# A change to a kernel

A Trainium2 kernel in raw Bass. Each change is traced through the code before it is run; then its result is given, and at the end why.

## The inputs

From the reference program:

~~~python
kernel_name = 'mk_lm_tower_d1_tok_ids256_r4_10e1e6'
~~~

The reference program's inputs, by name, type and shape:

~~~text
x: int32 [16, 512]
itok_BS_0_23: int32 [16, 512]
itok_BS_0_11: int32 [16, 512]
itok_BS_0_30: int32 [16, 512]
L0_tok_hw: float32 [4, 3]
L0_tok_ph: float32 [4, 3]
L0_tok_W1: float32 [24, 128]
L0_tok_b1: float32 [128]
L0_tok_W2: float32 [128, 64]
L0_tok_b2: float32 [64]
L0_tok_gamma: float32 [64]
L0_tok_beta: float32 [64]
L0_tok_Wres: float32 [24, 64]
L0_tok_bres: float32 [64]
L0_attn_Wq: float32 [512, 64]
L0_attn_Wk: float32 [64, 64]
L0_attn_Wv: float32 [64, 64]
L0_attn_Wo: float32 [64, 512]
L0_ffn_router_w1: float32 [64, 32]
L0_ffn_router_b1: float32 [32]
L0_ffn_router_w2: float32 [32, 6]
L0_ffn_router_b2: float32 [6]
L0_ffn_expert_w1: float32 [6, 64, 64]
L0_ffn_expert_b1: float32 [6, 64]
L0_ffn_expert_w2: float32 [6, 64, 64]
L0_ffn_expert_b2: float32 [6, 64]
L0_ffn_expert_w3: float32 [6, 64, 64]
L0_ffn_expert_b3: float32 [6, 64]
~~~

## The kernel

This version passes the check below. Parts that the changes do not touch are left out, as marked.

~~~python
import math
from contextlib import ExitStack
import numpy as np
import concourse.bass as bass
from concourse import mybir
B, S, C = 16, 512, 64
HEADS, KD = 8, 64
NE = 6
EP = NE // 2
HARM, PERIODS = 3, (7.0, 24.0, 12.0, 1.0)
FD = 2 * HARM * len(PERIODS)
FR = FD + 1
PAIRS = B // 2
TOK = 2 * S
HP = 2 * HEADS
HH = HP // 2
SLOTS = 4 * HP
PV_AT, MT_AT, TURN_AT = 13, 19, 22
GROUPS = 4
GCOL = B * S // GROUPS
LN_EPS = 1e-5
SCORE_SCALE = float(np.float32(1.0) / np.sqrt(KD // HEADS).astype(np.float32))
LAYOUT, WIDTH = {}, 0
for _name, _w in (("wv", 128), ("rw1", 128), ("e1", EP * 128), ("fourier", 7), ("wq", HEADS * 128),
                  ("wk", 128), ("wo", 4 * C), ("w1", 128), ("wres", 128), ("w2", C), ("gamma", C),
                  ("beta", C), ("rw2", NE), ("rb1", 1), ("e1b", EP), ("e2", EP * 128), ("e2b", EP),
                  ("e3", EP * 128), ("e3b", NE * C), ("ident", 128), ("rank", NE)):
    LAYOUT[_name] = (WIDTH, WIDTH + _w)
    WIDTH += _w
SPLIT = LAYOUT["e1"][1]
EARLY = LAYOUT["wq"][0]
P_H1, P_TOK, P_LNA, P_LNA2, P_LNB, P_LNB2 = (0, 2), (4, 6), 7, 10, 18, 21
P_T, P_V = (25, 27), (29, 31)
F_FIN, F_LN, F_LN2, F_T, F_R, F_L = 16, 17, 21, (25, 27), (29, 31), 33
F_GATE = 35
F_H1 = {(0, 0): 35, (0, 1): 36, (0, 2): 38, (1, 0): 43, (1, 1): 45, (1, 2): 46}
F_H2 = {(0, 0): 39, (0, 1): 41, (0, 2): 42, (1, 0): 48, (1, 1): 49, (1, 2): 51}
F_Y = (44, 46, 48, 50, 53, 55, 57, 59)
def tower(nc, ids, consts, out):
    F32, F32R, I32 = mybir.dt.float32, mybir.dt.float32r, mybir.dt.int32
    ALU, ACT, AX = mybir.AluOpType, mybir.ActivationFunctionType, mybir.AxisListType
    feat_dram = nc.dram_tensor("feat_scratch", (GROUPS, FR, GCOL), F32, kind="Internal").ap()
    ctx = ExitStack()
    with ctx:
        def sb(name, shape, dt=F32):
            return ctx.enter_context(nc.sbuf_tensor(name, shape, dt))
        def pb(name):
            return ctx.enter_context(nc.psum_tensor(name, [128, 512], F32))
        def sem(name):
            return ctx.enter_context(nc.semaphore(name))
        cst = sb("cst", [128, WIDTH])
        def k(name):
            return cst[:, LAYOUT[name][0]:LAYOUT[name][1]]
# ... lines 54 to 73 left out
        woz = sb("woz", [128, 2, 8, C])
        mt = sb("mt", [128, S])
        m = sb("m", [128, 2, 2, 4, HEADS, C])
        flat = m[:, :, :, :, :, :].rearrange("q a b j n c -> q (a b j n c)")
# ... lines 78 to 80 left out
        x2 = sb("x2", [128, 8, 2, C])
        xh = sb("xh", [128, TOK], F32R)
        xl = sb("xl", [128, TOK], F32R)
        rh = sb("rh", [128, TOK])
        gt = sb("gt", [128, 9, 8, NE])
        gs = sb("gs", [128, 10, 8])
        e1t = sb("e1t", [128, EP, S])
        e2t = sb("e2t", [128, EP, TOK])
        y = sb("y", [128, 2, NE, C])
# ... lines 90 to 92 left out
        m_bank, g_bank, r_bank, f_bank = pb("m_bank"), pb("g_bank"), pb("r_bank"), pb("f_bank")
# ... lines 94 to 97 left out
        (score, maxed, expd, rzd, wozd, pvd, mtd, turned_ps, mevd, gps, ghi, glo) = [
            sem(x) for x in ("score", "maxed", "expd", "rzd", "wozd", "pvd", "mtd", "turned_ps", "mevd", "gps", "ghi", "glo")]
        (h1_ps, h1_sb, tok_ps, tok_sb, h_sb, t_ps, kh_sb, kl_sb, v_ps, v_sb) = [
            sem(x) for x in ("h1_ps", "h1_sb", "tok_ps", "tok_sb", "h_sb", "t_ps", "kh_sb", "kl_sb", "v_ps", "v_sb")]
        ln_dve = [sem(f"ln_dve{n}") for n in range(3)]
        ln_pool = [sem(f"ln_pool{n}") for n in range(3)]
        (fin_ps, hatt_sb, x2t_ps, xh_sb, xl_sb, rh_ps, rh_sb, l_ps, gate, gate_act) = [
            sem(x) for x in ("fin_ps", "hatt_sb", "x2t_ps", "xh_sb", "xl_sb", "rh_ps", "rh_sb", "l_ps", "gate", "gate_act")]
        (e1_ps, e1_sb, e2_ps, e2_sb, y_ps, y_sb, y_pool, gated) = [
            sem(x) for x in ("e1_ps", "e1_sb", "e2_ps", "e2_sb", "y_ps", "y_sb", "y_pool", "gated")]
        LN_DVE, LN_POOL = 4, (6, 5, 5)
        GATE = 22
        def wait(eng, s, value):
            if isinstance(value, int) and value <= 0:
                return
            eng.wait_ge(s, value)
        block = ctx.enter_context(nc.Block())
        @block.sync
        def _(sp):
            sp.dma_start(ids_sb[:, :], ids).then_inc(load_ids, 16)
            sp.dma_start(cst[:, 0:EARLY], consts[:, 0:EARLY]).then_inc(load_cst, 16)
            sp.dma_start(cst[:, EARLY:], consts[:, EARLY:]).then_inc(load_cst2, 16)
            sp.wait_ge(feats, 1)
            for q in range(GROUPS):
                sp.dma_start(feat_dram[q, :, :], ang[32 * q:32 * q + FR, :]).then_inc(stored, 16)
            sp.wait_ge(stored, 16 * GROUPS)
            sp.wait_ge(feat_zero, 1)
            def fetch(i, grp, half):
                wait(sp, tok_ps, 2 * i)
                sp.dma_start(feat[0:FR, :], feat_dram[grp, :, half * TOK:(half + 1) * TOK]).then_inc(feat_in, 16)
            def store(i):
                sp.wait_ge(y_pool, 40 * i + 40)
                for b2 in range(2):
                    dst = out[2 * i + b2, :, :].rearrange("(h d) c -> d h c", d=KD)
                    sp.dma_start(dst, o[64 * b2:64 * b2 + 64, :, :]).then_inc(stored, 16)
            fetch(0, 0, 0)
            fetch(1, 0, 1)
            fetch(2, 1, 0)
            with sp.Fori(1, PAIRS - 3, 2) as i:
                fetch(i + 2, (i + 1) // 2, 1)
                store(i - 1)
                fetch(i + 3, (i + 3) // 2, 0)
                store(i)
            fetch(PAIRS - 1, GROUPS - 1, 1)
            for n in range(PAIRS - 4, PAIRS):
                store(n)
            sp.wait_ge(stored, 16 * GROUPS + 32 * PAIRS)
        @block.tensor
        def _(pe):
            wsl = {"wv": wsp[:, LAYOUT["wv"][0]:LAYOUT["wv"][1]],
                   "rw1": wsp[:, LAYOUT["rw1"][0]:LAYOUT["rw1"][1]],
                   "e1": wsp[:, LAYOUT["e1"][0]:LAYOUT["e1"][1]]}
            def both(dst, weights, high, low):
                pe.matmul(dst, weights, high, start=True, stop=False)
                return pe.matmul(dst, weights, low, start=False, stop=True)
            def scores(i, par, c):
                n, mm = c // 4, c % 4
                if mm == 0:
                    pe.wait_ge(glo, HP * i + n + 1)
                wait(pe, expd, SLOTS * i + c - 3)
                both(s_bank[mm][:, :], g[:, n % 2, mm * 128:(mm + 1) * 128],
                     kh[:, par, n // HEADS, :], kl[:, par, n // HEADS, :]).then_inc(score, 1)
            def queries(i, par, n):
                wait(pe, glo, HP * i + n)
                if n % 2 == 1:
                    wait(pe, mevd, HH * i + (n - 5) // 2)
                if n == 0:
                    wait(pe, kl_sb, 4 * i + 4)
                both(g_bank[:, :], qk[:, n % HEADS, :], kh[:, par, n // HEADS, :],
                     kl[:, par, n // HEADS, :]).then_inc(gps, 1)
            def pv(i, a, mm):
                if mm == 0:
                    pe.wait_ge(wozd, 2 * (HH * i + a) + 2)
                    wait(pe, mtd, HH * i + a)
                for hh in range(2):
                    last = pe.matmul(m_bank[64 * hh:64 * hh + 64, :], woz[:, a % 2, 4 * hh + mm, :],
                                     p[:, 8 * (a % 2) + 4 * hh + mm, :], start=(mm == 0), stop=(mm == 3))
                last.then_inc(pvd, 1)
            def turn(i, a, latest):
                pe.wait_ge(mtd, HH * i + a + 1)
                pe.wait_ge(glo, latest)
                for jj in range(4):
                    last = pe.transpose(g_bank[:, jj * 128:(jj + 1) * 128], mt[:, jj * 128:(jj + 1) * 128], k("ident"))
                last.then_inc(turned_ps, 1)
            def prep(kk, par, slot):
                for c in range(2):
                    if slot == P_H1[c]:
                        if c == 0:
                            pe.wait_ge(feat_in, 16 * kk + 16)
                        else:
                            pe.wait_ge(h1_sb, 2 * kk + 1)
                        pe.matmul(r_bank[:, :], k("w1"), feat[:, c * S:(c + 1) * S], start=True,
                                  stop=True).then_inc(h1_ps, 1)
                    if slot == P_TOK[c]:
                        pe.wait_ge(h1_sb, 2 * kk + 2)
                        if c:
                            pe.wait_ge(tok_sb, 2 * kk + 1)
                        for t in range(4):
                            cols = slice((4 * c + t) * 128, (4 * c + t + 1) * 128)
                            pe.matmul(r_bank[:, t * 128:(t + 1) * 128], feat[:, cols], k("wres"), start=True,
                                      stop=False, skip_group_check=True)
                            last = pe.matmul(r_bank[:, t * 128:t * 128 + C], h1t[:, cols], k("w2"), start=False,
                                             stop=True, skip_group_check=True)
                        last.then_inc(tok_ps, 1)
                    if slot == P_T[c]:
                        if c == 0:
                            pe.wait_ge(ln_pool[1], 5 * kk + 5)
                        else:
                            pe.wait_ge(kl_sb, 4 * kk + 2)
                        for t in range(4):
                            src = xn[:, 4 * c + t, :, :].rearrange("q a c -> q (a c)")
                            last = pe.transpose(r_bank[:, t * 128:(t + 1) * 128], src, k("ident"))
                        last.then_inc(t_ps, 1)
                    if slot == P_V[c]:
                        if c == 0:
                            pe.wait_ge(kl_sb, 4 * kk + 4)
                        else:
                            pe.wait_ge(v_sb, 4 * kk + 2)
                        def by_value_row(x):
                            return x[:, par, c, :].rearrange("q (a b) -> q b a", a=8)
                        both(r_bank[:, :], wsl["wv"], by_value_row(kh), by_value_row(kl)).then_inc(v_ps, 1)
            def ffn(i, par, slot):
                if slot == F_FIN:
                    pe.wait_ge(mevd, HH * i + HH)
                    for jj in range(4):
                        for b2 in range(2):
                            last = pe.matmul(f_bank[64 * b2:64 * b2 + 64, :], v[:, par, b2, jj, :],
                                             m[:, par, b2, jj, :, :], start=(jj == 0), stop=(jj == 3))
                    last.then_inc(fin_ps, 1)
                for c in range(2):
                    if slot == F_T[c]:
                        if c == 0:
                            pe.wait_ge(ln_pool[2], 5 * i + 5)
                        else:
                            pe.wait_ge(xl_sb, 2 * i + 1)
                        for t in range(4):
                            src = x2[:, 4 * c + t, :, :].rearrange("q a c -> q (a c)")
                            last = pe.transpose(f_bank[:, t * 128:(t + 1) * 128], src, k("ident"))
                        last.then_inc(x2t_ps, 1)
                    if slot == F_R[c]:
                        pe.wait_ge(xl_sb, 2 * i + 2)
                        if c:
                            pe.wait_ge(rh_sb, 2 * i + 1)
                        both(f_bank[:, :], wsl["rw1"], xh[:, c * S:(c + 1) * S],
                             xl[:, c * S:(c + 1) * S]).then_inc(rh_ps, 1)
                if slot == F_L:
                    pe.wait_ge(rh_sb, 2 * i + 2)
                    for t in range(8):
                        last = pe.matmul(f_bank[:, t * NE:(t + 1) * NE], rh[:, t * 128:(t + 1) * 128], k("rw2"),
                                         start=True, stop=True)
                    last.then_inc(l_ps, 1)
                for c in range(2):
                    for e in range(EP):
                        if slot == F_H1[c, e]:
                            if c == 0 and e == 0:
                                pe.wait_ge(gate, GATE * i + 2)
                            elif e:
                                pe.wait_ge(e1_sb, 6 * i + 3 * c + e)
                            else:
                                pe.wait_ge(e2_sb, 6 * i + 3)
                            both(f_bank[:, :], wsl["e1"][:, e * 128:(e + 1) * 128], xh[:, c * S:(c + 1) * S],
                                 xl[:, c * S:(c + 1) * S]).then_inc(e1_ps, 1)
                        if slot == F_H2[c, e]:
                            if e == 0:
                                pe.wait_ge(e1_sb, 6 * i + 3 * c + 3)
                            else:
                                pe.wait_ge(e2_sb, 6 * i + 3 * c + e)
                            pe.matmul(f_bank[:, :], k("e2")[:, e * 128:(e + 1) * 128], e1t[:, e, :], start=True,
                                      stop=True).then_inc(e2_ps, 1)
            def ffn_out(i, slot, prepped):
                for t in range(8):
                    if slot == F_Y[t]:
                        if t == 0:
                            if prepped:
                                pe.wait_ge(v_sb, 4 * (i + 2) + 4)
                            else:
                                wait(pe, y_sb, 8 * i)
                        else:
                            pe.wait_ge(y_sb, 8 * i + t)
                        if t % 4 == 0:
                            pe.wait_ge(e2_sb, 6 * i + 3 * (t // 4) + 3)
                        for e in range(EP):
                            last = pe.matmul(r_bank[:, e * 128:(e + 1) * 128], e2t[:, e, t * 128:(t + 1) * 128],
                                             k("e3")[:, e * 128:(e + 1) * 128], start=True, stop=True)
                        last.then_inc(y_ps, 1)
            def body(i, par, prev, nxt):
                for slot in range(SLOTS):
                    scores(i, par, slot)
                    if slot % 4 == 0 and (slot + 4 < SLOTS or nxt):
                        if slot + 4 < SLOTS:
                            queries(i, par, slot // 4 + 1)
                        else:
                            queries(i + 1, 1 - par, 0)
                    if slot % 2 == PV_AT % 2:
                        if slot >= PV_AT:
                            pv(i, (slot - PV_AT) // 8, (SLOTS + slot - PV_AT) % 8 // 2)
                        elif prev:
                            pv(i - 1, (SLOTS + slot - PV_AT) // 8, (SLOTS + slot - PV_AT) % 8 // 2)
                    if slot % 8 == TURN_AT % 8:
                        latest = HP * i + min(slot // 4 + 2, HP + nxt)
                        if slot >= TURN_AT:
                            turn(i, (slot - TURN_AT) // 8, latest)
                        elif prev:
                            turn(i - 1, (SLOTS + slot - TURN_AT) // 8, latest)
                    if nxt:
                        prep(i + 1, 1 - par, slot)
                    if prev:
                        ffn(i - 1, 1 - par, slot)
                        ffn_out(i - 1, slot, nxt)
            pe.wait_ge(load_cst, 16)
            pe.wait_ge(load_cst2, 16)
            for n in range(HEADS):
                pe.matmul(s_bank[n // 4][:, (n % 4) * 128:(n % 4 + 1) * 128], k("wq")[:, n * 128:(n + 1) * 128],
                          k("wk"), start=True, stop=True).then_inc(qk_ps, 1)
            pe.wait_ge(wsplit, 2)
            for slot in range(P_V[1] + 1):
                prep(0, 0, slot)
            pe.wait_ge(qk_lo, 2)
            queries(0, 0, 0)
            body(0, 0, False, True)
            with pe.Fori(1, PAIRS - 1, 2) as i:
                body(i, 1, True, True)
                body(i + 1, 0, True, True)
            body(PAIRS - 1, 1, True, False)
            for slot in range(SLOTS):
                if slot < PV_AT and slot % 2 == PV_AT % 2:
                    pv(PAIRS - 1, (SLOTS + slot - PV_AT) // 8, (SLOTS + slot - PV_AT) % 8 // 2)
                if slot < TURN_AT and slot % 8 == TURN_AT % 8:
                    turn(PAIRS - 1, (SLOTS + slot - TURN_AT) // 8, HP * PAIRS)
                ffn(PAIRS - 1, 1, slot)
                ffn_out(PAIRS - 1, slot, False)
        @block.scalar
        def _(act):
            def exps(i, c):
                act.wait_ge(maxed, SLOTS * i + c + 1)
                wait(act, pvd, 4 * (HH * i + c // 8 - 2) + c % 4 + 1)
                nc.scalar.activation(p[:, c % 16, :], s_bank[c % 4][:, :], ACT.Exp, bias=nmax[:, c % 16:c % 16 + 1],
                                     accum_out=z[:, c // 8 % 2, c % 8:c % 8 + 1]).then_inc(expd, 1)
            def queries_high(i, n):
                act.wait_ge(gps, HP * i + n + 1)
                nc.scalar.copy(g[:, n % 2, :], g_bank[:, :]).then_inc(ghi, 1)
            def copy_mt(i, a):
                act.wait_ge(pvd, 4 * (HH * i + a) + 4)
                nc.scalar.copy(mt[:, :], m_bank[:, :]).then_inc(mtd, 1)
            def copy_m(i, par, a):
                act.wait_ge(turned_ps, HH * i + a + 1)
                nc.scalar.copy(m[:, par, a // 4, :, 2 * (a % 4):2 * (a % 4) + 2, :].rearrange("q j n c -> q j (n c)"),
                               g_bank[:, :].rearrange("q (j c) -> q j c", j=4)).then_inc(mevd, 1)
            def head_pairs(i, par, slot, inner, prev):
                if slot % 8 == MT_AT % 8:
                    if slot >= MT_AT:
                        if inner:
                            copy_mt(i, (slot - MT_AT) // 8)
                    elif prev:
                        copy_mt(i - 1, (SLOTS + slot - MT_AT) // 8)
                if slot % 8 == TURN_AT % 8:
                    if slot >= TURN_AT:
                        if inner:
                            copy_m(i, par, (slot - TURN_AT) // 8)
                    elif prev:
                        copy_m(i - 1, 1 - par, (SLOTS + slot - TURN_AT) // 8)
            def prep(kk, par, slot):
                for c in range(2):
                    if slot == P_H1[c]:
                        act.wait_ge(h1_ps, 2 * kk + c + 1)
                        nc.scalar.activation(h1t[:, c * S:(c + 1) * S], r_bank[:, :], ACT.Relu).then_inc(h1_sb, 1)
                    if slot == P_T[c]:
                        act.wait_ge(t_ps, 2 * kk + c + 1)
                        for b2 in range(2):
                            nc.scalar.copy(keys(kh, par, b2, c), turned(b2)).then_inc(kh_sb, 1)
                    if slot == P_V[c]:
                        act.wait_ge(v_ps, 2 * kk + c + 1)
                        src = r_bank[:, :].rearrange("q (a b d) -> q a b d", b=2, d=C)
                        nc.scalar.copy(v[0:64, par, c, :, :], src[0:64, :, 0, :]).then_inc(v_sb, 1)
                        nc.scalar.copy(v[64:128, par, c, :, :], src[64:128, :, 1, :]).then_inc(v_sb, 1)
            def ffn(i, slot):
                for c in range(2):
                    if slot == F_T[c]:
                        act.wait_ge(x2t_ps, 2 * i + c + 1)
                        nc.scalar.copy(xh[:, c * S:(c + 1) * S], f_bank[:, :]).then_inc(xh_sb, 1)
                    if slot == F_R[c]:
                        act.wait_ge(rh_ps, 2 * i + c + 1)
                        nc.scalar.activation(rh[:, c * S:(c + 1) * S], f_bank[:, :], ACT.Relu,
                                             bias=k("rb1")).then_inc(rh_sb, 1)
                    for e in range(EP):
                        if slot == F_H1[c, e]:
                            act.wait_ge(e1_ps, 6 * i + 3 * c + e + 1)
                            nc.scalar.activation(e1t[:, e, :], f_bank[:, :], ACT.Relu,
                                                 bias=k("e1b")[:, e:e + 1]).then_inc(e1_sb, 1)
                if slot == F_GATE:
                    act.wait_ge(gate, GATE * i + 2)
                    nc.scalar.activation(gt[:, 1, :, :], gt[:, 0, :, :], ACT.Exp).then_inc(gate_act, 1)
                if slot == F_GATE + 5:
                    act.wait_ge(gate, GATE * i + 16)
                    nc.scalar.activation(gs[:, 7, :], gs[:, 6, :], ACT.Exp).then_inc(gate_act, 1)
            def body(i, par, prev, nxt):
                for slot in range(SLOTS):
                    exps(i, slot)
                    if slot % 4 == 0:
                        if slot + 4 < SLOTS:
                            queries_high(i, slot // 4 + 1)
                        elif nxt:
                            queries_high(i + 1, 0)
                    head_pairs(i, par, slot, True, prev)
                    if nxt:
                        prep(i + 1, 1 - par, slot)
                    if prev:
                        ffn(i - 1, slot)
            def keys(t, par, b2, c):
                return t[:, par, b2, :].rearrange("q (d hh) -> q d hh", d=8)[:, :, 32 * c:32 * c + 32].rearrange(
                    "q d (h e) -> q d h e", h=4)
            def turned(b2):
                return r_bank[:, :].rearrange("q (h b e d) -> q b d h e", h=4, b=2, e=8)[:, b2, :, :, :]
            act.wait_ge(angle, 9)
            nc.scalar.activation(turns[:, :], ang[:, :], ACT.Sin).then_inc(sine, 1)
            for q in range(2):
                act.wait_ge(qk_ps, 4 * q + 4)
                nc.scalar.activation(qk[:, 4 * q:4 * q + 4, :], s_bank[q][:, :].rearrange("q (n c) -> q n c", n=4),
                                     ACT.Copy, scale=SCORE_SCALE).then_inc(qk_hi, 1)
            for slot in range(P_V[1] + 2):
                prep(0, 0, slot)
            queries_high(0, 0)
            body(0, 0, False, True)
            with act.Fori(1, PAIRS - 1, 2) as i:
                body(i, 1, True, True)
                body(i + 1, 0, True, True)
            body(PAIRS - 1, 1, True, False)
            for slot in range(SLOTS):
                head_pairs(PAIRS, 0, slot, False, True)
                ffn(PAIRS - 1, slot)
        @block.vector
        def _(dve):
            def maxima(i, c):
                dve.wait_ge(score, SLOTS * i + c + 1)
                nc.vector.tensor_reduce(nmax[:, c % 16:c % 16 + 1], s_bank[c % 4][:, :], AX.X, ALU.max,
                                        negate=True).then_inc(maxed, 1)
            def queries_low(i, n):
                dve.wait_ge(ghi, HP * i + n + 1)
                nc.vector.tensor_tensor(g[64:128, n % 2, :], g_bank[64:128, :], g[64:128, n % 2, :].bitcast(F32),
                                        ALU.subtract).then_inc(glo, 1)
            def recip_sums(i, a):
                dve.wait_ge(expd, SLOTS * i + 8 * a + 8)
                nc.vector.reciprocal(rz[:, a % 2, :], z[:, a % 2, :]).then_inc(rzd, 1)
            def mean(n, i, x):
                nc.vector.tensor_reduce(st[n][:, 0, :], x, AX.X, ALU.add).then_inc(ln_dve[n], 1)
                dve.wait_ge(ln_dve[n], LN_DVE * i + 1)
                nc.vector.tensor_scalar(st[n][:, 1, :], st[n][:, 0, :], -1.0 / C, None,
                                        ALU.mult).then_inc(ln_dve[n], 1)
            def rstd(n, i):
                dve.wait_ge(ln_pool[n], LN_POOL[n] * i + 2)
                nc.vector.tensor_reduce(st[n][:, 2, :], sq[n][:, :, :], AX.X, ALU.add).then_inc(ln_dve[n], 1)
                dve.wait_ge(ln_dve[n], LN_DVE * i + 3)
                nc.vector.tensor_scalar(st[n][:, 3, :], st[n][:, 2, :], 1.0 / C, LN_EPS, ALU.mult,
                                        ALU.add).then_inc(ln_dve[n], 1)
            def keys(t, par, b2, c):
                return t[:, par, b2, :].rearrange("q (d hh) -> q d hh", d=8)[:, :, 32 * c:32 * c + 32].rearrange(
                    "q d (h e) -> q d h e", h=4)
            def turned(b2):
                return r_bank[:, :].rearrange("q (h b e d) -> q b d h e", h=4, b=2, e=8)[:, b2, :, :, :]
            def prep(kk, par, slot):
                for c in range(2):
                    if slot == P_TOK[c]:
                        dve.wait_ge(tok_ps, 2 * kk + c + 1)
                        nc.vector.tensor_copy(tok[:, 4 * c:4 * c + 4, :],
                                              r_bank[:, :].rearrange("q (t c) -> q t c", t=4)).then_inc(tok_sb, 1)
                    if slot == P_T[c]:
                        for b2 in range(2):
                            dve.wait_ge(kh_sb, 4 * kk + 2 * c + 2)
                            nc.vector.tensor_tensor(keys(kl, par, b2, c), turned(b2),
                                                    keys(kh, par, b2, c).bitcast(F32),
                                                    ALU.subtract).then_inc(kl_sb, 1)
                if slot == P_LNA:
                    dve.wait_ge(tok_sb, 2 * kk + 2)
                    mean(0, kk, tok[:, :, 0:C])
                if slot == P_LNA2:
                    rstd(0, kk)
                if slot == P_LNB:
                    dve.wait_ge(ln_pool[0], 6 * kk + 6)
                    nc.vector.scalar_tensor_tensor(out=h[:, par, :, :], in0=tok[:, :, C:], scalar=0.1,
                                                   in1=xc[0][:, :, :], op0=ALU.mult, op1=ALU.add).then_inc(h_sb, 1)
                    dve.wait_ge(h_sb, kk + 1)
                    mean(1, kk, h[:, par, :, :])
                if slot == P_LNB2:
                    rstd(1, kk)
            def bcast(x):
                return x.unsqueeze(2).to_broadcast([128, 8, NE])
            def gating(i, part):
                base = GATE * i
                def done(n, ins):
                    ins.then_inc(gate, 1)
                def after(n):
                    dve.wait_ge(gate, base + n)
                rank = k("rank").unsqueeze(1).to_broadcast([128, 8, NE])
                logits = f_bank[:, 0:8 * NE].rearrange("q (t e) -> q t e", t=8)
                G, V = (lambda n: gt[:, n, :, :]), (lambda n: gs[:, n, :])
                tt, red = nc.vector.tensor_tensor, nc.vector.tensor_reduce
                if part == 0:
                    dve.wait_ge(l_ps, i + 1)
# ... lines 496 to 530 left out
                if part == 5:
                    after(15)
                    done(17, tt(G(7), G(6), bcast(V(8)), ALU.is_equal))
                    dve.wait_ge(gate_act, 2 * i + 2)
                    done(18, nc.vector.tensor_scalar(V(9), V(7), 1.0, None, ALU.add))
                    after(18)
                    done(19, nc.vector.reciprocal(V(0), V(9)))
                    after(19)
                    done(20, tt(V(1), V(7), V(0), ALU.mult))
                if part == 6:
                    after(20)
                    tt(G(0), G(4), bcast(V(0)), ALU.mult).then_inc(gate, 1)
                    tt(G(1), G(7), bcast(V(1)), ALU.mult).then_inc(gate, 1)
                    after(22)
                    tt(G(8), G(0), G(1), ALU.add).then_inc(gated, 1)
            def ffn(i, par, slot):
                if slot == F_LN:
                    dve.wait_ge(fin_ps, i + 1)
                    nc.vector.tensor_tensor(hatt[:, :, :], h[:, par, :, :],
                                            f_bank[:, :].rearrange("q (t c) -> q t c", t=8),
                                            ALU.add).then_inc(hatt_sb, 1)
                    dve.wait_ge(hatt_sb, i + 1)
                    mean(2, i, hatt[:, :, :])
                if slot == F_LN2:
                    rstd(2, i)
                for c in range(2):
                    if slot == F_T[c]:
                        dve.wait_ge(xh_sb, 2 * i + c + 1)
                        nc.vector.tensor_tensor(xl[:, c * S:(c + 1) * S], f_bank[:, :],
                                                xh[:, c * S:(c + 1) * S].bitcast(F32),
                                                ALU.subtract).then_inc(xl_sb, 1)
                    for e in range(EP):
                        if slot == F_H2[c, e]:
                            dve.wait_ge(e2_ps, 6 * i + 3 * c + e + 1)
                            nc.vector.tensor_scalar(e2t[:, e, c * S:(c + 1) * S], f_bank[:, :],
                                                    k("e2b")[:, e:e + 1], 0.0, ALU.add, ALU.max).then_inc(e2_sb, 1)
                if slot == F_L + 1:
                    gating(i, 0)
                for part in range(1, 7):
                    if slot == F_GATE + part + (part > 4):
                        gating(i, part)
                for t in range(8):
                    if slot == F_Y[t]:
                        dve.wait_ge(y_ps, 8 * i + t + 1)
                        if t >= 2:
                            dve.wait_ge(y_pool, 40 * i + 5 * t - 5)
                        nc.vector.tensor_tensor(y[:, t % 2, :, :].rearrange("q e c -> q (e c)"), r_bank[:, 0:NE * C],
                                                k("e3b"), ALU.add).then_inc(y_sb, 1)
            def body(i, par, prev, nxt):
                for slot in range(SLOTS):
                    maxima(i, slot)
                    if slot % 4 == 1:
                        if slot + 4 < SLOTS:
                            queries_low(i, slot // 4 + 1)
                        elif nxt:
                            queries_low(i + 1, 0)
                    if slot % 8 == 1:
                        if slot >= 8:
                            recip_sums(i, slot // 8 - 1)
                        elif prev:
                            recip_sums(i - 1, HH - 1)
                    if nxt:
                        prep(i + 1, 1 - par, slot)
                    if prev:
                        ffn(i - 1, 1 - par, slot)
            def four(n):
                return cst[:, LAYOUT["fourier"][0] + n:LAYOUT["fourier"][0] + n + 1]
            period, harm, phase, quarter, shift, amp, one = (four(n) for n in range(7))
            two_pi = float(np.float32(2.0 * math.pi))
# ... lines 600 to 606 left out
            A, T = ang[:, :], turns[:, :]
            ts, stt = nc.vector.tensor_scalar, nc.vector.scalar_tensor_tensor
            nc.vector.memset(feat[:, :], 0.0).then_inc(feat_zero, 1)
            nc.vector.reciprocal(per_turn[:, :], period).then_inc(inverse, 1)
            dve.wait_ge(inverse, 1)
            ts(A, ids_sb[:, :], two_pi, per_turn[:, 0:1], ALU.mult, ALU.mult).then_inc(angle, 1)
# ... lines 613 to 624 left out
            ts(A, A, -pi, None, ALU.max).then_inc(angle, 1)
            nc.vector.tensor_copy(wsp[:, :], cst[:, 0:SPLIT]).then_inc(wsplit, 1)
            dve.wait_ge(wsplit, 1)
            nc.vector.tensor_tensor(wsp[64:128, :], cst[64:128, 0:SPLIT], wsp[64:128, :].bitcast(F32),
                                    ALU.subtract).then_inc(wsplit, 1)
            dve.wait_ge(sine, 1)
            ts(A, T, amp, one, ALU.mult, ALU.add).then_inc(feats, 1)
            for q in range(2):
                dve.wait_ge(qk_hi, q + 1)
                stt(out=qk[64:128, 4 * q:4 * q + 4, :].rearrange("q n c -> q (n c)"), in0=s_bank[q][64:128, :],
                    scalar=SCORE_SCALE, in1=qk[64:128, 4 * q:4 * q + 4, :].rearrange("q n c -> q (n c)").bitcast(F32),
                    op0=ALU.mult, op1=ALU.subtract).then_inc(qk_lo, 1)
            for slot in range(P_V[1] + 2):
                prep(0, 0, slot)
            queries_low(0, 0)
            body(0, 0, False, True)
            with dve.Fori(1, PAIRS - 1, 2) as i:
                body(i, 1, True, True)
                body(i + 1, 0, True, True)
            body(PAIRS - 1, 1, True, False)
            for slot in range(SLOTS):
                if slot == 1:
                    recip_sums(PAIRS - 1, HH - 1)
                ffn(PAIRS - 1, 1, slot)
        @block.gpsimd
        def _(pool):
            def over_sums(i, a):
                pool.wait_ge(rzd, HH * i + a + 1)
                for hh in range(2):
                    nc.gpsimd.tensor_tensor(woz[:, a % 2, 4 * hh:4 * hh + 4, :],
                                            k("wo").rearrange("q (m c) -> q m c", m=4),
                                            rz[:, a % 2, 4 * hh:4 * hh + 4].unsqueeze(2).to_broadcast([128, 4, C]),
                                            ALU.mult).then_inc(wozd, 1)
            def wide(x):
                return x.unsqueeze(2).to_broadcast([128, 8, C])
            def centre(n, i, x):
                pool.wait_ge(ln_dve[n], LN_DVE * i + 2)
                nc.gpsimd.tensor_tensor(xc[n][:, :, :], x, wide(st[n][:, 1, :]), ALU.add).then_inc(ln_pool[n], 1)
                pool.wait_ge(ln_pool[n], LN_POOL[n] * i + 1)
                nc.gpsimd.tensor_tensor(sq[n][:, :, :], xc[n][:, :, :], xc[n][:, :, :],
                                        ALU.mult).then_inc(ln_pool[n], 1)
            def normalise(n, i, *dsts):
                pool.wait_ge(ln_dve[n], LN_DVE * i + 4)
                nc.gpsimd.tensor_tensor(st[n][:, 4, :], st[n][:, 3, :], power[:, :], ALU.pow).then_inc(ln_pool[n], 1)
                pool.wait_ge(ln_pool[n], LN_POOL[n] * i + 3)
                for dst in dsts:
                    nc.gpsimd.tensor_tensor(dst, xc[n][:, :, :], wide(st[n][:, 4, :]),
                                            ALU.mult).then_inc(ln_pool[n], 1)
            def prep(kk, par, slot):
                if slot == P_LNA:
                    centre(0, kk, tok[:, :, 0:C])
                if slot == P_LNA2:
                    normalise(0, kk, xc[0][:, :, :])
                    pool.wait_ge(ln_pool[0], 6 * kk + 4)
                    for n, (w, op) in enumerate((("gamma", ALU.mult), ("beta", ALU.add))):
                        nc.gpsimd.tensor_tensor(xc[0][:, :, :], xc[0][:, :, :],
                                                k(w).unsqueeze(1).to_broadcast([128, 8, C]), op).then_inc(ln_pool[0], 1)
                        if n == 0:
                            pool.wait_ge(ln_pool[0], 6 * kk + 5)
                if slot == P_LNB:
                    centre(1, kk, h[:, par, :, :])
                if slot == P_LNB2:
                    normalise(1, kk, xn[:, :, 0, :], xn[:, :, 1, :])
            def ffn(i, slot):
                if slot == F_LN:
                    centre(2, i, hatt[:, :, :])
                if slot == F_LN2:
                    normalise(2, i, x2[:, :, 0, :], x2[:, :, 1, :])
                for t in range(8):
                    if slot == F_Y[t]:
                        base = 40 * i + 5 * t
                        if t == 0:
                            pool.wait_ge(gated, i + 1)
                            pool.wait_ge(stored, 16 * GROUPS + 32 * i)
                        pool.wait_ge(y_sb, 8 * i + t + 1)
                        yt, s2 = y[:, t % 2, :, :], ys[:, t % 2, :, :]
                        tt = nc.gpsimd.tensor_tensor
                        tt(yt, yt, gt[:, 8, t, :].unsqueeze(2).to_broadcast([128, NE, C]),
                           ALU.mult).then_inc(y_pool, 1)
                        pool.wait_ge(y_pool, base + 1)
                        tt(s2[:, 0:3, :], yt[:, 0:3, :], yt[:, 3:6, :], ALU.add).then_inc(y_pool, 1)
                        pool.wait_ge(y_pool, base + 2)
                        tt(s2[:, 3, :], s2[:, 0, :], s2[:, 1, :], ALU.add).then_inc(y_pool, 1)
                        tt(s2[:, 2, :], s2[:, 2, :], hatt[:, t, :], ALU.add).then_inc(y_pool, 1)
                        pool.wait_ge(y_pool, base + 4)
                        tt(o[:, t, :], s2[:, 2, :], s2[:, 3, :], ALU.add).then_inc(y_pool, 1)
            def body(i, par, prev, nxt):
                for slot in range(SLOTS):
                    if slot % 8 == 1:
                        if slot >= 8:
                            over_sums(i, slot // 8 - 1)
                        elif prev:
                            over_sums(i - 1, HH - 1)
                    if nxt:
                        prep(i + 1, 1 - par, slot)
                    if prev:
                        ffn(i - 1, slot)
# ... lines 722 to 735 left out
def laid_out(x):
    w = {n[3:]: np.asarray(a) for n, a in x.items() if n.startswith("L0_")}
    def rows(a):
        a = np.asarray(a, np.float32)
        a = a.reshape(a.shape[0], -1)
        return np.concatenate([a, np.zeros((128 - a.shape[0], a.shape[1]), np.float32)], 0)
    def every_row(a):
        return np.repeat(a.reshape(1, -1), 128, 0)
    def diagonal(a):
        d = np.zeros((EP, 2, a.shape[1], 2, a.shape[2]), np.float32)
        for e in range(2):
            d[:, e, :, e, :] = a[e::2]
        return d.transpose(1, 2, 0, 3, 4).reshape(2 * a.shape[1], -1)
    def cols(a):
        return a.reshape(EP, 2 * C).T
    parts = {}
    parts["wv"] = np.tile(w["attn_Wv"].T, (2, 2))
    r1 = np.tile(w["ffn_router_w1"], (2, 1))
    parts["rw1"] = np.concatenate([r1, np.zeros((128, 128 - r1.shape[1]), np.float32)], 1)
    parts["e1"] = np.tile(w["ffn_expert_w1"].transpose(1, 0, 2).reshape(C, -1), (2, 1))
    wq = w["attn_Wq"].reshape(HEADS, KD, C).transpose(1, 0, 2)
    parts["wq"] = rows(np.concatenate([wq, wq], 2))
    parts["wk"] = rows(np.tile(w["attn_Wk"], (1, 2)))
# ... lines 759 to 779 left out
    f[:FD, 1] = np.tile(np.repeat(np.arange(1, HARM + 1, dtype=np.float32), 2), n)
    f[:FD, 2] = np.repeat(w["tok_ph"].reshape(-1), 2)
    f[:FD, 3] = np.tile(np.array([0.0, 0.25], np.float32), n * HARM)
    f[:FD, 4] = np.tile(np.array([0.0, math.pi / 2], np.float32), n * HARM)
    f[:FD, 5] = np.repeat(w["tok_hw"].reshape(-1), 2)
    f[FD, 6] = 1.0
    parts["fourier"] = np.tile(f, (GROUPS, 1))
# ... lines 787 to 794 left out
def kernel(**inputs):
    import concourse.bacc as bacc
    from concourse.bass_utils import run_bass_kernel_spmd
    ids, consts = laid_out(inputs)
    nc = bacc.Bacc("TRN2", target_bir_lowering=False, num_devices=1)
    ids_d = nc.dram_tensor("ids", ids.shape, mybir.dt.from_np(ids.dtype), kind="ExternalInput").ap()
    cst_d = nc.dram_tensor("consts", consts.shape, mybir.dt.float32, kind="ExternalInput").ap()
    out_d = nc.dram_tensor("tower_out", (B, S, C), mybir.dt.float32, kind="ExternalOutput").ap()
    tower(nc, ids_d, cst_d, out_d)
    r = run_bass_kernel_spmd(nc, [{"ids": ids, "consts": consts}], core_ids=[0])
    return r.results[0]["tower_out"]
~~~

## The check

Each version is built for the chip and then run in the instruction-level simulator with its race detector on. The run must end, and the outputs must be finite and agree with the reference within bounds. A version can fail by a data race, a semaphore race, a deadlock, NaN or inf, wrong values, a read of memory that it has not written, or a refusal by the build. The simulator fills memory that was never written with NaN and refuses most reads of bytes that still belong to an earlier tile.

## Change 1, to the kernel above

~~~diff
--- before.py
+++ after.py
@@ -15,7 +15,7 @@
 HP = 2 * HEADS
 HH = HP // 2
 SLOTS = 4 * HP
-PV_AT, MT_AT, TURN_AT = 13, 19, 22
+PV_AT, MT_AT, TURN_AT = 12, 18, 23
 GROUPS = 4
 GCOL = B * S // GROUPS
 LN_EPS = 1e-5
@@ -29,13 +29,13 @@
     WIDTH += _w
 SPLIT = LAYOUT["e1"][1]
 EARLY = LAYOUT["wq"][0]
-P_H1, P_TOK, P_LNA, P_LNA2, P_LNB, P_LNB2 = (0, 2), (4, 6), 7, 10, 18, 21
-P_T, P_V = (25, 27), (29, 31)
+P_H1, P_TOK, P_LNA, P_LNA2, P_LNB, P_LNB2 = (2, 4), (6, 8), 9, 12, 20, 24
+P_T, P_V = (28, 30), (32, 33)
 F_FIN, F_LN, F_LN2, F_T, F_R, F_L = 16, 17, 21, (25, 27), (29, 31), 33
 F_GATE = 35
-F_H1 = {(0, 0): 35, (0, 1): 36, (0, 2): 38, (1, 0): 43, (1, 1): 45, (1, 2): 46}
-F_H2 = {(0, 0): 39, (0, 1): 41, (0, 2): 42, (1, 0): 48, (1, 1): 49, (1, 2): 51}
-F_Y = (44, 46, 48, 50, 53, 55, 57, 59)
+F_H1 = {(0, 0): 35, (0, 1): 37, (0, 2): 39, (1, 0): 41, (1, 1): 43, (1, 2): 45}
+F_H2 = {(0, 0): 38, (0, 1): 40, (0, 2): 42, (1, 0): 44, (1, 1): 46, (1, 2): 48}
+F_Y = (47, 49, 51, 53, 55, 57, 59, 61)
 def tower(nc, ids, consts, out):
     F32, F32R, I32 = mybir.dt.float32, mybir.dt.float32r, mybir.dt.int32
     ALU, ACT, AX = mybir.AluOpType, mybir.ActivationFunctionType, mybir.AxisListType
@@ -216,7 +216,7 @@
                         def by_value_row(x):
                             return x[:, par, c, :].rearrange("q (a b) -> q b a", a=8)
                         both(r_bank[:, :], wsl["wv"], by_value_row(kh), by_value_row(kl)).then_inc(v_ps, 1)
-            def ffn(i, par, slot):
+            def ffn(i, par, slot, prepped):
                 if slot == F_FIN:
                     pe.wait_ge(mevd, HH * i + HH)
                     for jj in range(4):
@@ -249,29 +249,25 @@
                 for c in range(2):
                     for e in range(EP):
                         if slot == F_H1[c, e]:
-                            if c == 0 and e == 0:
-                                pe.wait_ge(gate, GATE * i + 2)
-                            elif e:
+                            if c or e:
                                 pe.wait_ge(e1_sb, 6 * i + 3 * c + e)
-                            else:
-                                pe.wait_ge(e2_sb, 6 * i + 3)
-                            both(f_bank[:, :], wsl["e1"][:, e * 128:(e + 1) * 128], xh[:, c * S:(c + 1) * S],
+                            elif prepped:
+                                pe.wait_ge(v_sb, 4 * (i + 2) + 4)
+                            both(r_bank[:, :], wsl["e1"][:, e * 128:(e + 1) * 128], xh[:, c * S:(c + 1) * S],
                                  xl[:, c * S:(c + 1) * S]).then_inc(e1_ps, 1)
                         if slot == F_H2[c, e]:
-                            if e == 0:
-                                pe.wait_ge(e1_sb, 6 * i + 3 * c + 3)
+                            pe.wait_ge(e1_sb, 6 * i + 3 * c + e + 1)
+                            if c or e:
+                                pe.wait_ge(e2_sb, 6 * i + 3 * c + e)
                             else:
-                                pe.wait_ge(e2_sb, 6 * i + 3 * c + e)
+                                pe.wait_ge(gate, GATE * i + 2)
                             pe.matmul(f_bank[:, :], k("e2")[:, e * 128:(e + 1) * 128], e1t[:, e, :], start=True,
                                       stop=True).then_inc(e2_ps, 1)
-            def ffn_out(i, slot, prepped):
+            def ffn_out(i, slot):
                 for t in range(8):
                     if slot == F_Y[t]:
                         if t == 0:
-                            if prepped:
-                                pe.wait_ge(v_sb, 4 * (i + 2) + 4)
-                            else:
-                                wait(pe, y_sb, 8 * i)
+                            pe.wait_ge(e1_sb, 6 * i + 6)
                         else:
                             pe.wait_ge(y_sb, 8 * i + t)
                         if t % 4 == 0:
@@ -283,7 +279,7 @@
             def body(i, par, prev, nxt):
                 for slot in range(SLOTS):
                     scores(i, par, slot)
-                    if slot % 4 == 0 and (slot + 4 < SLOTS or nxt):
+                    if slot % 4 == 1 and (slot + 4 < SLOTS or nxt):
                         if slot + 4 < SLOTS:
                             queries(i, par, slot // 4 + 1)
                         else:
@@ -302,8 +298,8 @@
                     if nxt:
                         prep(i + 1, 1 - par, slot)
                     if prev:
-                        ffn(i - 1, 1 - par, slot)
-                        ffn_out(i - 1, slot, nxt)
+                        ffn(i - 1, 1 - par, slot, nxt)
+                        ffn_out(i - 1, slot)
             pe.wait_ge(load_cst, 16)
             pe.wait_ge(load_cst2, 16)
             for n in range(HEADS):
@@ -324,8 +320,8 @@
                     pv(PAIRS - 1, (SLOTS + slot - PV_AT) // 8, (SLOTS + slot - PV_AT) % 8 // 2)
                 if slot < TURN_AT and slot % 8 == TURN_AT % 8:
                     turn(PAIRS - 1, (SLOTS + slot - TURN_AT) // 8, HP * PAIRS)
-                ffn(PAIRS - 1, 1, slot)
-                ffn_out(PAIRS - 1, slot, False)
+                ffn(PAIRS - 1, 1, slot, False)
+                ffn_out(PAIRS - 1, slot)
         @block.scalar
         def _(act):
             def exps(i, c):
@@ -336,20 +332,11 @@
             def queries_high(i, n):
                 act.wait_ge(gps, HP * i + n + 1)
                 nc.scalar.copy(g[:, n % 2, :], g_bank[:, :]).then_inc(ghi, 1)
-            def copy_mt(i, a):
-                act.wait_ge(pvd, 4 * (HH * i + a) + 4)
-                nc.scalar.copy(mt[:, :], m_bank[:, :]).then_inc(mtd, 1)
             def copy_m(i, par, a):
                 act.wait_ge(turned_ps, HH * i + a + 1)
                 nc.scalar.copy(m[:, par, a // 4, :, 2 * (a % 4):2 * (a % 4) + 2, :].rearrange("q j n c -> q j (n c)"),
                                g_bank[:, :].rearrange("q (j c) -> q j c", j=4)).then_inc(mevd, 1)
             def head_pairs(i, par, slot, inner, prev):
-                if slot % 8 == MT_AT % 8:
-                    if slot >= MT_AT:
-                        if inner:
-                            copy_mt(i, (slot - MT_AT) // 8)
-                    elif prev:
-                        copy_mt(i - 1, (SLOTS + slot - MT_AT) // 8)
                 if slot % 8 == TURN_AT % 8:
                     if slot >= TURN_AT:
                         if inner:
@@ -393,7 +380,7 @@
             def body(i, par, prev, nxt):
                 for slot in range(SLOTS):
                     exps(i, slot)
-                    if slot % 4 == 0:
+                    if slot % 4 == 1:
                         if slot + 4 < SLOTS:
                             queries_high(i, slot // 4 + 1)
                         elif nxt:
@@ -438,6 +425,9 @@
             def recip_sums(i, a):
                 dve.wait_ge(expd, SLOTS * i + 8 * a + 8)
                 nc.vector.reciprocal(rz[:, a % 2, :], z[:, a % 2, :]).then_inc(rzd, 1)
+            def copy_mt(i, a):
+                dve.wait_ge(pvd, 4 * (HH * i + a) + 4)
+                nc.vector.tensor_copy(mt[:, :], m_bank[:, :]).then_inc(mtd, 1)
             def mean(n, i, x):
                 nc.vector.tensor_reduce(st[n][:, 0, :], x, AX.X, ALU.add).then_inc(ln_dve[n], 1)
                 dve.wait_ge(ln_dve[n], LN_DVE * i + 1)
@@ -579,11 +569,16 @@
             def body(i, par, prev, nxt):
                 for slot in range(SLOTS):
                     maxima(i, slot)
-                    if slot % 4 == 1:
+                    if slot % 4 == 2:
                         if slot + 4 < SLOTS:
                             queries_low(i, slot // 4 + 1)
                         elif nxt:
                             queries_low(i + 1, 0)
+                    if slot % 8 == MT_AT % 8:
+                        if slot >= MT_AT:
+                            copy_mt(i, (slot - MT_AT) // 8)
+                        elif prev:
+                            copy_mt(i - 1, (SLOTS + slot - MT_AT) // 8)
                     if slot % 8 == 1:
                         if slot >= 8:
                             recip_sums(i, slot // 8 - 1)
@@ -645,6 +640,8 @@
             for slot in range(SLOTS):
                 if slot == 1:
                     recip_sums(PAIRS - 1, HH - 1)
+                if slot < MT_AT and slot % 8 == MT_AT % 8:
+                    copy_mt(PAIRS - 1, (SLOTS + slot - MT_AT) // 8)
                 ffn(PAIRS - 1, 1, slot)
         @block.gpsimd
         def _(pool):
~~~

### Trace

1. Hunks in order.
- Constants: PV_AT/MT_AT/TURN_AT become 12/18/23. The P_* slots move (H1 2,4; TOK 6,8; LNA 9; LNA2 12; LNB 20; LNB2 24; T 28,30; V 32,33). F_H1, F_H2 and F_Y are respaced.
- PE `ffn`: gains `prepped`. F_H1 writes `r_bank` instead of `f_bank`. The F_H1 and F_H2 waits are rewritten (e1_sb, v_sb, e2_sb, gate).
- PE `ffn_out`: the t=0 wait becomes e1_sb 6i+6.
- PE, ACT and DVE bodies: the `queries` stages move to slots ≡1, 1, 2 mod 4.
- `copy_mt` moves from ACT to DVE (`m_bank`, `mt`, pvd, mtd), in the body and in the tail.

2. Slot arithmetic for pv. SLOTS=64, HP=16, HH=8. pv(a,mm) sits at slot 12+8a+2mm. For a=0 that is 12,14,16,18. For a=6 it is 60, 62, then 0 and 2 of the next body: (64+0-12)=52 gives a=6, mm=2, and slot 2 gives mm=3. a=7 takes 4..10. The tail tests `slot < PV_AT and slot % 2 == 0`, which gives 0..10, so none is lost. copy_mt(a) is at 18+8a: a=5 at 58, a=6 at 2, a=7 at 10. The DVE tail condition picks exactly 2 and 10. turn(a) is at 23+8a: a=5 at 63, a=6 at 7, a=7 at 15. The PE tail and the ACT `head_pairs(PAIRS, 0, slot, False, True)` both use 7 and 15. The counts of pvd, mtd, turned_ps and mevd agree.

3. Is `copy_mt` legal and ordered on DVE? `nc.vector.tensor_copy(mt[:, :], m_bank[:, :])` reads fp32 PSUM and writes fp32 SBUF, which VectorE may do. It waits for pvd 4(8i+a)+4, the last matmul of the group. The next group's mm=0 waits for `mtd, HH * i + a`, so `m_bank` is not shared in time. `mt` is overwritten at DVE slot 18+8a, while turn(a-1) reads it at PE slot 15+8a. That transpose precedes pv(a,3) on PE, and the Trainium skill's TensorE page says matmuls start and complete in program order, so pvd covers the read. For a=0 the previous turn is at slot 15 and the pvd increment at slot 18.

4. Can DVE at slot 18 block PE? DVE runs maxima(18), then queries_low(5), then copy_mt(0). queries_low(5) needs ghi from ACT slot 17, which needs gps from PE slot 17. pv(0,3) is issued at PE slot 18 before prep and ffn. PE reaches it after scores(18), which needs only expd 64i+15. At slot 2, copy_mt(i-1,6) needs pv(6,3) at PE slot 2, ahead of P_H1 and its feat_in wait. No cycle appears.

5. `g_bank` and the query shift. queries(n) is at PE slot 4(n-1)+1, high at ACT on the same slot number, low at DVE one later; n=15 is at 57 and the next pair's n=0 at 61. scores(c=20) waits for glo 16i+6, from DVE slot 18. Does turn fall between its neighbours? At slot 23, latest is 16i+7, low(6) at DVE slot 22. queries(7) at slot 25 waits for mevd 8i+1, which is copy_m(0) at ACT slot 23. At slot 63, latest is 16i+17, low(i+1,0) at DVE slot 62; in the last pair min gives 16, low(15). queries(i+1,1) at slot 1 waits for mevd 8(i+1)-2, six copies, the sixth at ACT slot 63. Slots 7 and 15 need glo 3 and 5, from DVE slots 6 and 14. Each producer comes first.

6. `p`, `woz`, `z`. exps(c=8a+3) waits for pvd of (a-2,3), at PE slot 8a+2, before scores(8a+3). c=8a+2 needs (a-2,2), at slot 8a. pv(a,0) at slot 12+8a needs over_sums(a), at Pool slot 9+8a after recip_sums at DVE slot 9+8a, which needs expd 8a+8. over_sums(a) rewrites woz[a%2] only after expd 8a+8, hence after score 8a+7 and after pv(a-2,3) on PE.

7. New prep order. P_H1[0] at slot 2 waits only for feat_in; is DVE's last read of `r_bank` (F_Y[7], slot 61) ordered before it? DVE issues queries_low(i+1,0) at slot 62, after that read, and VectorE is a strict FIFO. PE's scores(i+1,0) waits for that glo. In body 0 the last reader is ACT's P_V[1] copy; queries_high(0,0) follows it on ACT, then low, then glo 1. Both uses are ordered.

The layer-norm chain: DVE slot 9 mean, Pool slot 9 centre, slot 12 rstd and normalise, slot 20 waits for ln_pool[0] 6kk+6. `h[:, par]` is rewritten at DVE slot 20, while F_LN reads the same parity at slot 17, earlier on the same engine, and DVE waits there for that instruction's `hatt_sb` count. LNB2 at 24 feeds P_T at 28 through ln_pool[1]. P_T[1] waits for kl_sb 4kk+2, P_V[0] for kl_sb 4kk+4, P_V[1] at 33 for v_sb 4kk+2, made at ACT slot 32. Start-up ranges use P_V[1] and so reach slot 33. Pool's start-up is left out.

8. F_H1 in `r_bank`. In a middle body i, `pe.wait_ge(v_sb, 4 * (i + 2) + 4)` with argument i-1 means 4(i+1)+4, all of prep(i+1)'s value copies, made at ACT slots 32 and 33; F_H1[0,0] is at 35. With `prepped` False it has no wait of its own; who last read `r_bank`? In body 7 it is F_Y[7] of body 6, ordered by glo as in step 7. In the tail there are no scores. The last reader is DVE slot 61 of body 7. PE tail slot 7 runs turn(7,6), which waits for mtd from DVE tail slot 2, later on DVE than that read; F_T[1]'s xl_sb wait covers it too. The tail is ordered.

Later F_H1 wait for e1_sb 6i+3c+e: (0,1) 6i+1, (1,0) 6i+3, (1,2) 6i+5, each the previous evacuation. F_Y[0] at 47 waits for e1_sb 6i+6, after F_H1[1,2] at 45.

9. `e1t` has one slice per e, reused by c=1. PE order is H2[0,0] 38, H2[0,1] 40, H1[1,0] 41, H2[0,2] 42, H1[1,1] 43, H1[1,2] 45. ACT's rewrite of slice e waits for e1_ps of H1[1,e], which follows H2[0,e] on PE: 41>38, 43>40, 45>42. H2 reads wait for e1_sb 6i+3c+e+1, the matching write.

10. `f_bank`. F_FIN at 16 waits for mevd 8i+8 (ACT slot 15); its earlier content H2[1,2] was read before e2_sb 6i+6, which F_Y[4] at slot 55 awaited. H2[0,0] follows the logits and waits for `gate, GATE * i + 2`, the guard that formerly stood before F_H1[0,0] in the same bank. The lines of gating behind count 2 are left out. ACT's GATE stage reads gt after that same count. The count must come by slot 35, since ACT slot 35 waits for it, so the wait at slot 38 asks for no count that ACT does not already await. Other H2 wait for e2_sb 6i+3c+e.

11. Slots 38..42 on DVE interleave H2 evacuations with gating parts. ACT slot 40 needs gate 16 and DVE part 5 at slot 41 needs gate_act 2; neither waits for a later slot. F_Y: DVE t=7 needs y_pool 40i+30, Pool t=5 at slot 57, after over_sums(6), whose recip_sums is earlier in DVE slot 57. Pool t=0 needs gated from DVE slot 42 and store(i-1). SP's fetches wait for tok_ps, now from slots 6 and 8, still early in a body. F_Y[4] needs e2_sb 6i+6 from DVE slot 48, before 55.

12. Weighing. No wait counts an increment at a later slot, and every reused bank or buffer has a closing wait. The riskiest new access is F_H1[0,0] writing `r_bank` with no wait in the unprepped tail; `pe.wait_ge(mtd, HH * i + a + 1)` in turn closes it, because mtd now comes from DVE after its last `r_bank` read. Remaining doubt lies in the left-out lines. The forecast is a pass.

Verdict before the run: it passes the check (chance of passing: 88 in 100).

### Result

The version failed with a data race.

~~~text
PsumBankConflict: PSUM bank conflict (core 0): Activation READ(f_bank) and the earlier PE WRITE(f_bank) both use PSUM bank 7, partitions 0-31, and nothing orders them: the earlier instruction is PE instruction #523 and engine Activation is only synchronized with PE instructions through #518.
Prior Instruction I-1114 :  PE Matmult wait:S[gate]>=R[PE_tmp_1111] out=[dt.float32@f_bank_set:[[512, 128], [1, 512]]] in=[dt.float32@e1t_set:[[1536, 128], [1, 512]], dt.float32@cst_set+2513:[[3802, 128], [1, 128]]] start_tensor_calc=True stop_tensor_calc=True tile_size=(128, 128) tile_position=(0, 0)  update:S[e2_ps]++1
Current Instruction I-3493 : ACT Activation wait:S[e1_ps]>=R[Activation_tmp_3490] out=[dt.float32@e1t_set+512:[[1536, 128], [1, 512]]] in=[dt.float32@f_bank_set:[[512, 128], [1, 512]], dt.float32@cst_set+2511:[[3802, 128], [1, 1]], 1, 0] func=ActivationFunctionType.Relu  update:S[e1_sb]++1
~~~

## Trying a fix

The message pairs ACT's Relu into `e1t_set+512`, the slice for e=1, with PE's earlier `e2` matmul from `e1t_set` that waits on `gate`: `F_H2[0, 0]`, slot 38. PE instruction #523 writes `f_bank`; ACT is synchronized only through #518. The change sends `F_H1` to `both(r_bank[:, :], ...)` but leaves ACT's evacuation reading `f_bank[:, :]`. At slot 37 ACT counts `e1_ps` for H1[0,1], yet reads the bank that H2[0,0] may write: that matmul needs only the first `e1_sb` and `gate`. Without the conflict the data would still be wrong. ACT must read the bank whose matmul it counted. Redirecting that one read serves all six `F_H1` slots and keeps the two-bank overlap; moving PE back would undo the change. DVE's `F_H2` read already matches its `f_bank` writer.

~~~diff
--- before.py
+++ after.py
@@ -370,5 +370,5 @@
                         if slot == F_H1[c, e]:
                             act.wait_ge(e1_ps, 6 * i + 3 * c + e + 1)
-                            nc.scalar.activation(e1t[:, e, :], f_bank[:, :], ACT.Relu,
+                            nc.scalar.activation(e1t[:, e, :], r_bank[:, :], ACT.Relu,
                                                  bias=k("e1b")[:, e:e + 1]).then_inc(e1_sb, 1)
                 if slot == F_GATE:
~~~

ACT now reads what `e1_ps` announces, and `e1_sb` again orders that read before the next H1 write of `r_bank` and before `F_Y[0]`. Meanwhile `f_bank` passes from the logits to H2 and DVE alone, under `gate` and `e2_sb`. No count or buffer changes. The remaining risk is a second fault in the moved slots or in the left-out start-up and gating lines; the printed waits close, so a pass is likely. Chance of passing: 90 in 100.

The patched version failed with a data race.

~~~text
PsumBankConflict: PSUM bank conflict (core 0): PE WRITE(g_bank) and the earlier Activation READ(g_bank) both use PSUM bank 5, partitions 0-31, and nothing orders them: the earlier instruction is Activation instruction #869 and engine PE is only synchronized with Activation instructions through #868. Two engines may not access one 2048-byte PSUM bank within the same 32-partition quadrant at the same time, reads included and whether or not their bytes overlap (here partitions 0-127 on Activation and 0-127 on PE): the bank is one single-ported RAM per partition and the hardware does not arbitrate. On trn2 the NEFF runs to completion and NRT reports TRAINIUM_NC_ERROR_TYPE_PSUM_COLLISION (NRT_EXEC_COMPLETED_WITH_ERR, code 1004), a colliding read can return corrupted data and a colliding Activation or DVE write is mostly dropped; measured for every pairing of a PE write, an Activation read or write and a DVE read or write in one block, clean across quadrants and across banks. Order the two with a semaphore wait, or put them on different banks. (neuron-cc's scheduler fences such pairs, in a
~~~

### A second try, on top of the first

The first cause was right and that fault is gone; another one it hid now shows. PE writes `g_bank` unordered with ACT's read #869, PE being synchronized with ACT only through #868; the message's end is cut. In bodies, the odd `queries` after each `turn` waits for `mevd`. The tail has no `queries`: `turn(7,6)` at slot 7 follows slot 63's `turn(7,5)`, then `turn(7,7)` at 15. `turn` waits only for `mtd` and `glo`. ACT formerly raised `mtd` after the previous `copy_m`, which ordered that read. Moving `copy_mt` to DVE removed this, so #869 is likely `copy_m` of a=5. Each turn must count all earlier `copy_m` reads, `HH * i + a`; placed in `turn`, one wait mends both tail turns.

~~~diff
--- before.py
+++ after.py
@@ -176,4 +176,5 @@
             def turn(i, a, latest):
                 pe.wait_ge(mtd, HH * i + a + 1)
+                wait(pe, mevd, HH * i + a)
                 pe.wait_ge(glo, latest)
                 for jj in range(4):
~~~

Before turn a of pair i, exactly `HH * i + a` copies exist, so the wait covers the last `g_bank` read by ACT; `glo` covers the query reads. It cannot hang: the previous `copy_m` sits eight slots earlier, and in bodies `queries` has already awaited it. For the first turn the helper skips zero. Other orders that rested on ACT raising `mtd` were recounted for `mt`, `m_bank` and `r_bank`; left-out lines remain the risk. Chance of passing: 90 in 100.

The patched version passed the check.

The runs confirm both repairs: the first message disappeared after the `r_bank` edit, and the check passed with the `mevd` wait added; the patched version was not run on a chip. Both races are cured and no part of the change is given up. In bodies the wait repeats one that `queries` already makes. The first try's "the printed waits close" was false: `turn` in the tail lacked one. The second try's "likely" can be settled: counting the printed ACT instructions in order makes #869 the `copy_m` of pair 7, a=5, last in slot 63 of the last body, and #868 the exponential before it.

## Why change 1 failed

A wait on a matmul's count covers what PE did up to that matmul, in any bank, but not what PE issues later. A consumer that reads another bank than that matmul wrote gets other data, and it may meet a later PE write there. Before change 1, H1 and H2 shared `f_bank`, and F_H2[0,0] waited for e1_sb 6i+3, after all three ACT reads.

The second rule is that a semaphore moved to another engine no longer orders the old engine's earlier work by itself; it does so only as far as the new engine has waited for that work. In the tail, low(15)'s glo follows only ACT slot 57, and pv for a=7 reaches back only to the slot-63 exponential, issued before copy_m.

A chip is exposed to both races. The skill's PSUM page says a TensorE write and a ScalarE read of one bank and quadrant at once raise `PSUM_COLLISION`. Apart from timing, `e1t` never receives an `F_H1` product in the failing version, by the code alone; the result shown is the race, not an output.

The trace in hindsight. Step 8 failed: "(0,1) 6i+1, (1,0) 6i+3, (1,2) 6i+5, each the previous evacuation." It assumed that the ACT increment follows a read of `r_bank`. No hunk touches the printed ACT read; quoting that line would have shown the fault. Step 9's waits do name the right writes of `e1t`, but it too did not ask which bank the evacuation reads, and step 10 omitted ACT as a reader of `f_bank`.

Step 5 checks only the bodies, where `queries` separates successive turns with a wait on mevd, and step 2 lists the tail turns without asking what orders them. Step 8 even used the move of mtd to DVE as a guard for `r_bank`, without asking what mtd from ACT had guarded in `g_bank`. Step 12's claim that every reused bank has a closing wait falls with both races. Its "Remaining doubt lies in the left-out lines" was wrong too: both faults lay in printed lines.

To carry over. When a matmul's output moves to another PSUM bank, quote the operand of the instruction that evacuates it, even where the diff leaves that line alone. When an instruction moves to another engine, recheck which earlier reads and writes of the old engine its semaphore used to order, the tail included.
